# A change to a kernel

A Trainium2 kernel in raw Bass. Each change is traced through the code before it is run; then its result is given, and at the end why.

## The inputs

From the reference program:

~~~python
kernel_name = 'mk_cond_resid_d1_seqx_r4_355262'
_drawn_inputs = setup_inputs
def setup_inputs(seed: int=0):
    np.random.seed(seed)
    _w = jnp.asarray
    def _rec_inputs():
        import jax
        import jax.numpy as jnp
        _rk = jax.random.key(seed)
        x = -0.000125 + 0.9999 * jax.random.normal(jax.random.fold_in(_rk, 1), (8, 512, 256), jnp.float32)
        _lenS = 512 - jax.random.randint(jax.random.fold_in(_rk, 7), (8,), 0, max(1, 512 // 4) + 1, jnp.int32)
        _lenS2 = 512 - jax.random.randint(jax.random.fold_in(_rk, 8), (8,), 0, max(1, 512 // 4) + 1, jnp.int32)
        cond_1024 = -0.00493535 + 1.00056 * jax.random.normal(jax.random.fold_in(_rk, 11), (8, 256), jnp.float32)
        return (x, cond_1024)
    x, cond_1024 = _rec_inputs()
    def _L0_cond_setup():
        import jax, jax.numpy as jnp
        import numpy as np
        import math
        N, T, D, H = (64, 128, 256, 256)
        def lstm_forward(x, h0, Wx, Wh, b):
            Hd = h0.shape[1]
            xW = jnp.einsum('ntd,dg->ntg', x, Wx) + b
            c0 = jnp.zeros_like(h0)
            def step(carry, xw_t):
                prev_h, prev_c = carry
                a = xw_t + prev_h @ Wh
                i = jax.nn.sigmoid(a[:, :Hd])
                f = jax.nn.sigmoid(a[:, Hd:2 * Hd])
                o = jax.nn.sigmoid(a[:, 2 * Hd:3 * Hd])
                g = jnp.tanh(a[:, 3 * Hd:])
                next_c = f * prev_c + i * g
                next_h = o * jnp.tanh(next_c)
                return ((next_h, next_c), next_h)
            (_, _), hs = jax.lax.scan(step, (h0, c0), jnp.swapaxes(xW, 0, 1))
            return jnp.swapaxes(hs, 0, 1)
        key = jax.random.key(seed)
        k1, k2, k3, k4 = jax.random.split(key, 4)
        x = jax.random.normal(k1, (N, T, D), dtype=jnp.float32)
        h0 = jax.random.normal(k2, (N, H), dtype=jnp.float32)
        Wx = jax.random.normal(k3, (D, 4 * H), dtype=jnp.float32) / math.sqrt(D)
        Wh = jax.random.normal(k4, (H, 4 * H), dtype=jnp.float32) / math.sqrt(H)
        b = jnp.zeros((4 * H,), dtype=jnp.float32)
        return {'x': x, 'h0': h0, 'Wx': Wx, 'Wh': Wh, 'b': b}
    _L0_cond_all = _L0_cond_setup()
    _L0_cond_in = {k: v for k, v in _L0_cond_all.items() if k in ('Wx', 'Wh', 'b')}
    del _L0_cond_all
    return {'x': x, 'cond_1024': cond_1024, 'L0_cond_Wx': _L0_cond_in['Wx'], 'L0_cond_Wh': _L0_cond_in['Wh'], 'L0_cond_b': _L0_cond_in['b']}
def setup_inputs(seed=0):
    import zlib
    import numpy as np
    out = dict(_drawn_inputs(seed))
    spreads = {'L0_cond_b': (0.0, 0.1)}
    factors = {}
    for name, (base, spread) in spreads.items():
        noise = np.random.default_rng([zlib.crc32(name.encode()), seed]).standard_normal(out[name].shape)
        drawn = base * np.exp(spread * noise) if base else spread * noise
        out[name] = jnp.asarray(drawn.astype(out[name].dtype))
    for name, factor in factors.items():
        out[name] = (out[name] * factor).astype(out[name].dtype)
    return out
~~~

## The kernel

This version passes the check below.

~~~python
import concourse.bass as bass
from concourse import mybir
from contextlib import ExitStack
def lstm_residual(nc, x, h0, Wx, Wh, b, out):
    fp32 = mybir.dt.float32
    bf16 = mybir.dt.bfloat16
    ALU = mybir.AluOpType
    ACT = mybir.ActivationFunctionType
    AX = mybir.AxisListType
    N, T, D = x.shape
    HID = h0.shape[1]
    P = 128
    KD = D // P
    C = HID // P
    G = 4
    REF_GATE = [3, 1, 0, 2]
    PARTS = 3
    TS = 16
    COLS = TS * N
    HALVES = 2
    STEPS = TS * HALVES
    TURNS = T // STEPS
    GROUPS = T // TS
    TILES = C * G
    PIECES = 2
    PS = TS // PIECES
    LOADS = G * PARTS
    EARLY = 7
    ctx = ExitStack()
    with ctx:
        def sb(name, shape, dt=fp32):
            return ctx.enter_context(nc.sbuf_tensor(name, shape, dt))
        def ps(name, shape, dt=fp32):
            return ctx.enter_context(nc.psum_tensor(name, shape, dt))
        def sem(name):
            return ctx.enter_context(nc.semaphore(name))
        wx = sb("wx", [P, KD, G * HID])
        wh = sb("wh", [P, C, G * HID])
        wh_rest = sb("wh_rest", [P, C, G * HID])
        wh_part = [sb(f"wh_part{p}", [P, C, G * HID], bf16) for p in range(PARTS)]
        bias_raw = sb("bias_raw", [P, TILES])
        bias = sb("bias", [P, TILES])
        ident = sb("ident", [P, P])
        ident_bf = sb("ident_bf", [P, P], bf16)
        x_rows = [sb(f"x_rows{h}", [COLS, D]) for h in range(HALVES)]
        xT = [sb(f"xT{h}", [P, KD, COLS]) for h in range(HALVES)]
        XZ = [sb(f"XZ{h}", [P, PARTS * TILES * COLS]) for h in range(HALVES)]
        h0_rows = sb("h0_rows", [N, HID])
        H = [sb(f"H{h}", [P, C * PARTS * COLS]) for h in range(HALVES)]
        H0 = sb("H_init", [P, C * PARTS * N])
        halves = sb("halves", [P, C, PS * N])
        h_half = [sb(f"h_half{p}", [P, C, PS * N]) for p in range(PIECES)]
        yT = sb("yT", [P, C, COLS])
        y_rows = sb("y_rows", [COLS, D])
        X = [[sb(f"X{p}{c}", [P, 1 + G, N]) for c in range(C)] for p in range(2)]
        FI = [sb(f"FI{c}", [P, 2, N]) for c in range(C)]
        Z = [[ps(f"Z{p}{c}", [P, 512]) for c in range(C)] for p in range(2)]
        XP = [ps(f"XP{p}", [P, 512]) for p in range(2)]
        xT_ps = ps("xT_ps", [P, 512])
        y_ps = ps("y_ps", [P, 512])
        SUMS = slice(PARTS * G * N, (PARTS + 1) * G * N)
        TANH_C = slice(SUMS.stop, SUMS.stop + N)
        wx_in = sem("wx_in")
        wh_in = sem("wh_in")
        bias_in = sem("bias_in")
        h0_in = sem("h0_in")
        x_in = [sem(f"x_in{h}") for h in range(HALVES)]
        consts_made = sem("consts_made")
        ident_bf_made = sem("ident_bf_made")
        bias_made = sem("bias_made")
        wh_split = sem("wh_split")
        h0_T = sem("h0_T")
        h0_copied = sem("h0_copied")
        H0_split = sem("H0_split")
        xT_made = sem("xT_made")
        xT_copied = sem("xT_copied")
        xp_made = sem("xp_made")
        xp_copied = sem("xp_copied")
        xz_rest = sem("xz_rest")
        z_done = [sem(f"z_done{c}") for c in range(C)]
        summed = [sem(f"summed{c}") for c in range(C)]
        gates_done = [sem(f"gates_done{c}") for c in range(C)]
        fi_done = [sem(f"fi_done{c}") for c in range(C)]
        S_done = [sem(f"S_done{c}") for c in range(C)]
        tanh_done = [sem(f"tanh_done{c}") for c in range(C)]
        H_done = [sem(f"H_done{c}") for c in range(C)]
        rest_done = [sem(f"rest_done{c}") for c in range(C)]
        state_done = [sem(f"state_done{c}") for c in range(C)]
        half_done = sem("half_done")
        yT_done = sem("yT_done")
        y_made = sem("y_made")
        y_copied = sem("y_copied")
        y_out = sem("y_out")
        H_val = [t[:, :].rearrange("q (c p t n) -> q c p t n", c=C, p=PARTS, t=TS) for t in H]
        H_up = [t[:, :].bitcast(bf16).rearrange("q (c p t n u) -> q c p t n u", c=C, p=PARTS, t=TS, u=2) for t in H]
        H0_val = H0[:, :].rearrange("q (p c n) -> q p c n", c=C, p=PARTS)
        H0_up = H0[:, :].bitcast(bf16).rearrange("q (p c n u) -> q p c n u", c=C, p=PARTS, u=2)
        XZ_val = [t[:, :].rearrange("q (p j t) -> q p j t", p=PARTS, j=TILES) for t in XZ]
        XZ_up = [t[:, :].bitcast(bf16).rearrange("q (p j t u) -> q p j t u", p=PARTS, j=TILES, u=2) for t in XZ]
        def gate_w(w, k, g, c):
            at = REF_GATE[g] * HID + c * P
            return w[:, k, at:at + P]
        MMS = TILES * KD
        def proj_step(m):
            return 1 + m * 12 // MMS
        block = ctx.enter_context(nc.Block())
        def turns(eng, body):
            body(0, True, False)
            with eng.Fori(1, TURNS - 1) as i:
                body(i, False, False)
            body(TURNS - 1, False, True)
        @block.sync
        def _(sp):
            def load_x(i, half):
                t0 = i * STEPS + half * TS
                src = x[:, bass.ds(t0, TS), :].rearrange("n t d -> t n d")
                sp.dma_start(x_rows[half][:, :], src).then_inc(x_in[half], 16)
            def store_y(t0):
                dst = out[:, bass.ds(t0, TS), :].rearrange("n t d -> t n d")
                sp.dma_start(dst, y_rows[:, :]).then_inc(y_out, 16)
            sp.dma_start(h0_rows[:, :], h0).then_inc(h0_in, 16)
            load_x(0, 0)
            sp.dma_start(wx[:, :, :], Wx.rearrange("(k p) n -> p k n", p=P)).then_inc(wx_in, 16)
            for g in range(G):
                for c in range(C):
                    at = REF_GATE[g] * HID + c * P
                    j = c * G + g
                    sp.dma_start(bias_raw[:, j:j + 1], b[at:at + P].rearrange("(p a) -> p a", a=1)).then_inc(bias_in, 16)
            load_x(0, 1)
            def body(i, first, last):
                for half in range(HALVES):
                    g = i * HALVES + half
                    if not last:
                        sp.wait_ge(xT_made, g + 1)
                        load_x(i + 1, half)
                    if not (first and half == 0):
                        sp.wait_ge(y_copied, g)
                        store_y(i * STEPS + half * TS - TS)
            turns(sp, body)
            sp.wait_ge(y_copied, GROUPS)
            store_y(T - TS)
            sp.wait_ge(y_out, 16 * GROUPS)
        @block.gpsimd
        def _(pool):
            nc.gpsimd.memset(ident[:, :], 0.0).then_inc(consts_made, 1)
            nc.gpsimd.memset(halves[:, :, :], 0.5).then_inc(consts_made, 1)
            pool.wait_ge(consts_made, 2)
            nc.gpsimd.affine_select(out=ident[:, :], in_=ident[:, :], compare_op=ALU.not_equal, fill=1.0, base=0,
                                    pattern=[[-1, P]], channel_multiplier=1).then_inc(consts_made, 1)
            def split_xz(g, half, j0, j1):
                lot = j0 // (j1 - j0)
                lots = TILES // (j1 - j0)
                pool.wait_ge(xp_copied, g * TILES + j1)
                for p in range(1, PARTS):
                    if p > 1:
                        pool.wait_ge(xz_rest, (g * lots + lot) * (PARTS - 1) + p - 1)
                    nc.gpsimd.tensor_tensor(XZ_val[half][:, p, j0:j1, :], XZ_val[half][:, p - 1, j0:j1, :],
                                            XZ_up[half][:, p - 1, j0:j1, :, 1], ALU.subtract).then_inc(xz_rest, 1)
            def residual(g, half, piece):
                done = g * TS + (piece + 1) * PS
                for c in range(C):
                    pool.wait_ge(H_done[c], done)
                if not (isinstance(g, int) and g == 0):
                    pool.wait_ge(y_made, g)
                pool.wait_ge(xT_copied, g + 1)
                s0, s1 = piece * PS, (piece + 1) * PS
                nc.gpsimd.tensor_tensor(h_half[piece][:, :, :], H_val[half][:, :, 0, s0:s1, :].rearrange("q c t n -> q c (t n)"),
                                        halves[:, :, :], ALU.mult).then_inc(half_done, 1)
                pool.wait_ge(half_done, g * PIECES + piece + 1)
                nc.gpsimd.tensor_tensor(yT[:, :, s0 * N:s1 * N], h_half[piece][:, :, :], xT[half][:, :, s0 * N:s1 * N],
                                        ALU.add).then_inc(yT_done, 1)
            for j in range(0, TILES, 2):
                split_xz(0, 0, j, j + 2)
            def body(i, first, last):
                for half in range(HALVES):
                    g = i * HALVES + half
                    more = not (last and half == 1)
                    if not (first and half == 0):
                        residual(g - 1, 1 - half, 1)
                    for j in range(0, TILES // 2, 2):
                        if more:
                            split_xz(g + 1, 1 - half, j, j + 2)
                    residual(g, half, 0)
                    for j in range(TILES // 2, TILES, 2):
                        if more:
                            split_xz(g + 1, 1 - half, j, j + 2)
            turns(pool, body)
            residual(GROUPS - 1, 1, 1)
        @block.scalar
        def _(act):
            act.dma_start(wh[:, :, :], Wh.rearrange("(k p) n -> p k n", p=P)).then_inc(wh_in, 16)
            def copy_xT(g, half):
                act.wait_ge(xT_made, g + 1)
                if not isinstance(g, int) or g >= 2:
                    act.wait_ge(yT_done, (g - 1) * PIECES)
                nc.scalar.activation(xT[half][:, :, :].rearrange("p k c -> p (k c)"), xT_ps[:, 0:KD * COLS],
                                     ACT.Copy).then_inc(xT_copied, 1)
            def copy_xp(g, half, j):
                act.wait_ge(xp_made, g * TILES + j + 1)
                nc.scalar.activation(XZ_val[half][:, 0, j, :], XP[j % 2][:, 0:COLS], ACT.Identity,
                                     bias=bias[:, j:j + 1], scale=1.0 if j % G == 0 else 0.5).then_inc(xp_copied, 1)
            def copy_y(g):
                act.wait_ge(y_made, g + 1)
                if not (isinstance(g, int) and g == 0):
                    act.wait_ge(y_out, 16 * g)
                nc.scalar.activation(y_rows[:, :], y_ps[:, 0:D], ACT.Copy).then_inc(y_copied, 1)
            act.wait_ge(h0_T, 1)
            nc.scalar.activation(H0[:, 0:C * N], y_ps[:, 0:C * N], ACT.Copy, scale=2.0).then_inc(h0_copied, 1)
            copy_xT(0, 0)
            act.wait_ge(bias_made, 2)
            for j in range(TILES):
                copy_xp(0, 0, j)
            def step(t, s):
                par = s % 2
                for c in range(C):
                    act.wait_ge(summed[c], t + 1)
                    nc.scalar.activation(X[par][c][:, 1:1 + G, :].rearrange("q g n -> q (g n)"),
                                         Z[par][c][:, SUMS],
                                         ACT.Tanh).then_inc(gates_done[c], 1)
                for c in range(C):
                    act.wait_ge(S_done[c], t + 2)
                    nc.scalar.activation(Z[par][c][:, TANH_C], X[1 - par][c][:, 0, :], ACT.Tanh,
                                         scale=0.5).then_inc(tanh_done[c], 1)
            def body(i, first, last):
                for half in range(HALVES):
                    g = i * HALVES + half
                    more = not (last and half == 1)
                    for s in range(TS):
                        step(i * STEPS + half * TS + s, s)
                        if s == 0 and more:
                            copy_xT(g + 1, 1 - half)
                        if s == 2 and not (first and half == 0):
                            copy_y(g - 1)
                        for j in range(TILES):
                            if more and proj_step(KD * j + KD - 1) + 1 == s:
                                copy_xp(g + 1, 1 - half, j)
            turns(act, body)
            copy_y(GROUPS - 1)
        @block.vector
        def _(dve):
            for c in range(C):
                nc.vector.memset(X[0][c][:, 0, :], 0.0).then_inc(S_done[c], 1)
            dve.wait_ge(consts_made, 3)
            nc.vector.tensor_copy(ident_bf[:, :], ident[:, :]).then_inc(ident_bf_made, 1)
            dve.wait_ge(bias_in, 16 * TILES)
            nc.vector.tensor_scalar(bias[:, :], bias_raw[:, :], 0.5, None, ALU.mult).then_inc(bias_made, 1)
            dve.wait_ge(bias_made, 1)
            nc.vector.tensor_copy(bias[:, 0:TILES:G], bias_raw[:, 0:TILES:G]).then_inc(bias_made, 1)
            dve.wait_ge(wh_in, 16)
            sig = slice(0, 3 * HID)
            tan = slice(3 * HID, 4 * HID)
            nc.vector.tensor_scalar(wh[:, :, sig], wh[:, :, sig], 0.25, None, ALU.mult).then_inc(wh_split, 1)
            nc.vector.tensor_scalar(wh[:, :, tan], wh[:, :, tan], 0.5, None, ALU.mult).then_inc(wh_split, 1)
            dve.wait_ge(wh_split, 2)
            nc.vector.tensor_copy(wh_part[0][:, :, :], wh[:, :, :]).then_inc(wh_split, 1)
            dve.wait_ge(wh_split, 3)
            nc.vector.tensor_tensor(wh_rest[:, :, :], wh[:, :, :], wh_part[0][:, :, :],
                                    ALU.subtract).then_inc(wh_split, 1)
            dve.wait_ge(wh_split, 4)
            nc.vector.tensor_copy(wh_part[1][:, :, :], wh_rest[:, :, :]).then_inc(wh_split, 1)
            dve.wait_ge(wh_split, 5)
            nc.vector.tensor_tensor(wh_part[2][:, :, :], wh_rest[:, :, :], wh_part[1][:, :, :],
                                    ALU.subtract).then_inc(wh_split, 1)
            dve.wait_ge(h0_copied, 1)
            for p in range(1, PARTS):
                if p > 1:
                    dve.wait_ge(H0_split, p - 1)
                nc.vector.tensor_tensor(H0_val[:, p, :, :], H0_val[:, p - 1, :, :], H0_up[:, p - 1, :, :, 1],
                                        ALU.subtract).then_inc(H0_split, 1)
            def add_parts(t, s, c):
                z = Z[s % 2][c]
                dve.wait_ge(z_done[c], t + 1)
                nc.vector.tensor_reduce(z[:, SUMS],
                                        z[:, 0:PARTS * G * N].rearrange("q (p m) -> q m p", p=PARTS),
                                        axis=AX.X, op=ALU.add).then_inc(summed[c], 1)
            def products(t, s, c):
                now = X[s % 2][c]
                dve.wait_ge(gates_done[c], t + 1)
                nc.vector.scalar_tensor_tensor(out=FI[c][:, :, :], in0=now[:, 2:4, :], scalar=1.0,
                                               in1=now[:, 0:2, :], op0=ALU.add, op1=ALU.mult).then_inc(fi_done[c], 1)
            def cell(t, s, c):
                dve.wait_ge(fi_done[c], t + 1)
                nc.vector.scalar_tensor_tensor(out=X[1 - s % 2][c][:, 0, :], in0=FI[c][:, 0, :], scalar=0.5,
                                               in1=FI[c][:, 1, :], op0=ALU.mult, op1=ALU.add).then_inc(S_done[c], 1)
            def state(t, half, s, c):
                dve.wait_ge(tanh_done[c], t + 1)
                nc.vector.scalar_tensor_tensor(out=H_val[half][:, c, 0, s, :], in0=X[s % 2][c][:, 4, :], scalar=1.0,
                                               in1=Z[s % 2][c][:, TANH_C], op0=ALU.add, op1=ALU.mult).then_inc(H_done[c], 1)
            def rest(t, half, s, c, p, before, after):
                dve.wait_ge(before, t + 1)
                nc.vector.tensor_tensor(H_val[half][:, c, p + 1, s, :], H_val[half][:, c, p, s, :],
                                        H_up[half][:, c, p, s, :, 1], ALU.subtract).then_inc(after, 1)
            def step(t, half, s):
                add_parts(t, s, 0)
                products(t, s, 0)
                add_parts(t, s, 1)
                cell(t, s, 0)
                products(t, s, 1)
                state(t, half, s, 0)
                cell(t, s, 1)
                rest(t, half, s, 0, 0, H_done[0], rest_done[0])
                rest(t, half, s, 0, 1, rest_done[0], state_done[0])
                state(t, half, s, 1)
                rest(t, half, s, 1, 0, H_done[1], rest_done[1])
                rest(t, half, s, 1, 1, rest_done[1], state_done[1])
            def body(i, first, last):
                for half in range(HALVES):
                    if not first:
                        dve.wait_ge(half_done, (i * HALVES + half - 1) * PIECES)
                    for s in range(TS):
                        step(i * STEPS + half * TS + s, half, s)
            turns(dve, body)
        @block.tensor
        def _(pe):
            def transpose_x(g, half, i):
                pe.wait_ge(x_in[half], 16 * (i + 1))
                if not (isinstance(g, int) and g == 0):
                    pe.wait_ge(xT_copied, g)
                for k in range(KD):
                    last = nc.tensor.transpose(xT_ps[:, k * COLS:(k + 1) * COLS], x_rows[half][:, k * P:(k + 1) * P],
                                               ident[:, :])
                last.then_inc(xT_made, 1)
            def project(g, half, m):
                j, k = divmod(m, KD)
                if m == 0:
                    pe.wait_ge(xT_copied, g + 1)
                if k == 0 and not (isinstance(g, int) and g == 0 and j < 2):
                    pe.wait_ge(xp_copied, g * TILES + j - 1)
                mm = nc.tensor.matmul(XP[j % 2][:, 0:COLS], gate_w(wx, k, j % G, j // G), xT[half][:, k, :],
                                      start=k == 0, stop=k == KD - 1)
                if k == KD - 1:
                    mm.then_inc(xp_made, 1)
            def transpose_y(g):
                pe.wait_ge(yT_done, (g + 1) * PIECES)
                if not (isinstance(g, int) and g == 0):
                    pe.wait_ge(y_copied, g)
                for c in range(C):
                    last = nc.tensor.transpose(y_ps[:, c * P:(c + 1) * P], yT[:, c, :], ident[:, :])
                last.then_inc(y_made, 1)
            def open_step(g, half, s):
                if s == 0:
                    pe.wait_ge(xz_rest, (g + 1) * (TILES // 2) * (PARTS - 1))
                for c in range(C):
                    nc.tensor.matmul(Z[s % 2][c][:, 0:PARTS * G * N], ident_bf[:, :],
                                     XZ_up[half][:, :, c * G:(c + 1) * G, s * N:(s + 1) * N, 1],
                                     start=True, stop=False, skip_group_check=True)
            def recur(s, k, c, first, end, moving, last_k):
                z = Z[s % 2][c][:, 0:PARTS * G * N].rearrange("q (p g n) -> q p g n", p=PARTS, g=G)
                for n in range(first, end):
                    g, part = divmod(n, PARTS)
                    mm = nc.tensor.matmul(z[:, :, g, :], gate_w(wh_part[part], k, g, c), moving, start=False,
                                          stop=last_k, skip_group_check=True)
                if last_k:
                    mm.then_inc(z_done[c], 1)
            pe.wait_ge(consts_made, 3)
            pe.wait_ge(h0_in, 16)
            for c in range(C):
                mm = nc.tensor.transpose(y_ps[:, c * N:(c + 1) * N], h0_rows[:, c * P:(c + 1) * P], ident[0:N, 0:N])
            mm.then_inc(h0_T, 1)
            transpose_x(0, 0, 0)
            pe.wait_ge(wx_in, 16)
            for m in range(MMS):
                project(0, 0, m)
            pe.wait_ge(ident_bf_made, 1)
            open_step(0, 0, 0)
            pe.wait_ge(wh_split, 6)
            def body(i, first, last):
                for half in range(HALVES):
                    g = i * HALVES + half
                    more = not (last and half == 1)
                    for s in range(TS):
                        t = i * STEPS + half * TS + s
                        start = first and half == 0 and s == 0
                        if start:
                            moving = [H0_up[:, :, k, :, 1] for k in range(C)]
                        elif s == 0:
                            moving = [H_up[1 - half][:, k, :, TS - 1, :, 1] for k in range(C)]
                        else:
                            moving = [H_up[half][:, k, :, s - 1, :, 1] for k in range(C)]
                        if start:
                            pe.wait_ge(H0_split, PARTS - 1)
                        else:
                            pe.wait_ge(state_done[0], t)
                        recur(s, 0, 0, 0, LOADS, moving[0], False)
                        recur(s, 0, 1, 0, EARLY, moving[0], False)
                        if not start:
                            pe.wait_ge(state_done[1], t)
                        recur(s, 1, 0, 0, LOADS, moving[1], True)
                        recur(s, 0, 1, EARLY, LOADS, moving[0], False)
                        recur(s, 1, 1, 0, LOADS, moving[1], True)
                        if s < TS - 1:
                            open_step(g, half, s + 1)
                        elif more:
                            open_step(g + 1, 1 - half, 0)
                        if s == 0 and more:
                            transpose_x(g + 1, 1 - half, i + half)
                        if s == 1 and not (first and half == 0):
                            transpose_y(g - 1)
                        for m in range(MMS):
                            if more and proj_step(m) == s:
                                project(g + 1, 1 - half, m)
            turns(pe, body)
            transpose_y(GROUPS - 1)
_INS = ["x", "cond_1024", "L0_cond_Wx", "L0_cond_Wh", "L0_cond_b"]
_OUT = ((8, 512, 256), "float32")
def kernel(**inputs):
    import numpy as _np
    import concourse.bacc as _bacc
    from concourse import mybir as _mybir
    from concourse.bass_utils import run_bass_kernel_spmd as _run
    nc = _bacc.Bacc("TRN2", target_bir_lowering=False, num_devices=1)
    arrays, args = {}, []
    for name in _INS:
        a = _np.ascontiguousarray(inputs[name])
        arrays[f"in_{name}"] = a
        args.append(nc.dram_tensor(f"in_{name}", a.shape, _mybir.dt.from_np(a.dtype), kind="ExternalInput").ap())
    args.append(nc.dram_tensor("out_0", _OUT[0], _mybir.dt.from_np(_np.dtype(_OUT[1])), kind="ExternalOutput").ap())
    lstm_residual(nc, *args)
    r = _run(nc, [arrays], core_ids=[0])
    return r.results[0]["out_0"]
~~~

## The check

Each version is built for the chip and then run in the instruction-level simulator with its race detector on. The run must end, and the outputs must be finite and agree with the reference within bounds. A version can fail by a data race, a semaphore race, a deadlock, NaN or inf, wrong values, a read of memory that it has not written, or a refusal by the build. The simulator fills memory that was never written with NaN and refuses most reads of bytes that still belong to an earlier tile.

## Change 1, to the kernel above

~~~diff
--- before.py
+++ after.py
@@ -24,8 +24,9 @@
     TILES = C * G
     PIECES = 2
     PS = TS // PIECES
-    LOADS = G * PARTS
-    EARLY = 7
+    FIRST = G - 1
+    LOADS = FIRST * PARTS
+    EARLY = 5
     ctx = ExitStack()
     with ctx:
         def sb(name, shape, dt=fp32):
@@ -54,12 +55,15 @@
         y_rows = sb("y_rows", [COLS, D])
         X = [[sb(f"X{p}{c}", [P, 1 + G, N]) for c in range(C)] for p in range(2)]
         FI = [sb(f"FI{c}", [P, 2, N]) for c in range(C)]
+        o_sum = [sb(f"o_sum{c}", [P, N]) for c in range(C)]
         Z = [[ps(f"Z{p}{c}", [P, 512]) for c in range(C)] for p in range(2)]
-        XP = [ps(f"XP{p}", [P, 512]) for p in range(2)]
-        xT_ps = ps("xT_ps", [P, 512])
-        y_ps = ps("y_ps", [P, 512])
-        SUMS = slice(PARTS * G * N, (PARTS + 1) * G * N)
+        ZO = [ps(f"ZO{c}", [P, 512]) for c in range(C)]
+        XP = ps("XP", [P, 512])
+        T_ps = ps("T_ps", [P, 512])
+        ZCOLS = slice(0, PARTS * FIRST * N)
+        SUMS = slice(ZCOLS.stop, ZCOLS.stop + FIRST * N)
         TANH_C = slice(SUMS.stop, SUMS.stop + N)
+        OCOLS = slice(0, PARTS * N)
         wx_in = sem("wx_in")
         wh_in = sem("wh_in")
         bias_in = sem("bias_in")
@@ -78,6 +82,9 @@
         xp_copied = sem("xp_copied")
         xz_rest = sem("xz_rest")
         z_done = [sem(f"z_done{c}") for c in range(C)]
+        o_done = [sem(f"o_done{c}") for c in range(C)]
+        o_summed = [sem(f"o_summed{c}") for c in range(C)]
+        o_tanh = [sem(f"o_tanh{c}") for c in range(C)]
         summed = [sem(f"summed{c}") for c in range(C)]
         gates_done = [sem(f"gates_done{c}") for c in range(C)]
         fi_done = [sem(f"fi_done{c}") for c in range(C)]
@@ -100,9 +107,7 @@
         def gate_w(w, k, g, c):
             at = REF_GATE[g] * HID + c * P
             return w[:, k, at:at + P]
-        MMS = TILES * KD
-        def proj_step(m):
-            return 1 + m * 12 // MMS
+        PROJ = 2
         block = ctx.enter_context(nc.Block())
         def turns(eng, body):
             body(0, True, False)
@@ -193,19 +198,19 @@
                 act.wait_ge(xT_made, g + 1)
                 if not isinstance(g, int) or g >= 2:
                     act.wait_ge(yT_done, (g - 1) * PIECES)
-                nc.scalar.activation(xT[half][:, :, :].rearrange("p k c -> p (k c)"), xT_ps[:, 0:KD * COLS],
+                nc.scalar.activation(xT[half][:, :, :].rearrange("p k c -> p (k c)"), T_ps[:, 0:KD * COLS],
                                      ACT.Copy).then_inc(xT_copied, 1)
             def copy_xp(g, half, j):
                 act.wait_ge(xp_made, g * TILES + j + 1)
-                nc.scalar.activation(XZ_val[half][:, 0, j, :], XP[j % 2][:, 0:COLS], ACT.Identity,
+                nc.scalar.activation(XZ_val[half][:, 0, j, :], XP[:, 0:COLS], ACT.Identity,
                                      bias=bias[:, j:j + 1], scale=1.0 if j % G == 0 else 0.5).then_inc(xp_copied, 1)
             def copy_y(g):
                 act.wait_ge(y_made, g + 1)
                 if not (isinstance(g, int) and g == 0):
                     act.wait_ge(y_out, 16 * g)
-                nc.scalar.activation(y_rows[:, :], y_ps[:, 0:D], ACT.Copy).then_inc(y_copied, 1)
+                nc.scalar.activation(y_rows[:, :], T_ps[:, 0:D], ACT.Copy).then_inc(y_copied, 1)
             act.wait_ge(h0_T, 1)
-            nc.scalar.activation(H0[:, 0:C * N], y_ps[:, 0:C * N], ACT.Copy, scale=2.0).then_inc(h0_copied, 1)
+            nc.scalar.activation(H0[:, 0:C * N], T_ps[:, 0:C * N], ACT.Copy, scale=2.0).then_inc(h0_copied, 1)
             copy_xT(0, 0)
             act.wait_ge(bias_made, 2)
             for j in range(TILES):
@@ -214,10 +219,12 @@
                 par = s % 2
                 for c in range(C):
                     act.wait_ge(summed[c], t + 1)
-                    nc.scalar.activation(X[par][c][:, 1:1 + G, :].rearrange("q g n -> q (g n)"),
+                    nc.scalar.activation(X[par][c][:, 1:G, :].rearrange("q g n -> q (g n)"),
                                          Z[par][c][:, SUMS],
                                          ACT.Tanh).then_inc(gates_done[c], 1)
                 for c in range(C):
+                    act.wait_ge(o_summed[c], t + 1)
+                    nc.scalar.activation(X[par][c][:, G, :], o_sum[c][:, :], ACT.Tanh).then_inc(o_tanh[c], 1)
                     act.wait_ge(S_done[c], t + 2)
                     nc.scalar.activation(Z[par][c][:, TANH_C], X[1 - par][c][:, 0, :], ACT.Tanh,
                                          scale=0.5).then_inc(tanh_done[c], 1)
@@ -232,7 +239,7 @@
                         if s == 2 and not (first and half == 0):
                             copy_y(g - 1)
                         for j in range(TILES):
-                            if more and proj_step(KD * j + KD - 1) + 1 == s:
+                            if more and s == PROJ + j:
                                 copy_xp(g + 1, 1 - half, j)
             turns(act, body)
             copy_y(GROUPS - 1)
@@ -270,9 +277,12 @@
             def add_parts(t, s, c):
                 z = Z[s % 2][c]
                 dve.wait_ge(z_done[c], t + 1)
-                nc.vector.tensor_reduce(z[:, SUMS],
-                                        z[:, 0:PARTS * G * N].rearrange("q (p m) -> q m p", p=PARTS),
+                nc.vector.tensor_reduce(z[:, SUMS], z[:, ZCOLS].rearrange("q (p m) -> q m p", p=PARTS),
                                         axis=AX.X, op=ALU.add).then_inc(summed[c], 1)
+            def add_o_parts(t, c):
+                dve.wait_ge(o_done[c], t + 1)
+                nc.vector.tensor_reduce(o_sum[c][:, :], ZO[c][:, OCOLS].rearrange("q (p m) -> q m p", p=PARTS),
+                                        axis=AX.X, op=ALU.add).then_inc(o_summed[c], 1)
             def products(t, s, c):
                 now = X[s % 2][c]
                 dve.wait_ge(gates_done[c], t + 1)
@@ -283,6 +293,7 @@
                 nc.vector.scalar_tensor_tensor(out=X[1 - s % 2][c][:, 0, :], in0=FI[c][:, 0, :], scalar=0.5,
                                                in1=FI[c][:, 1, :], op0=ALU.mult, op1=ALU.add).then_inc(S_done[c], 1)
             def state(t, half, s, c):
+                dve.wait_ge(o_tanh[c], t + 1)
                 dve.wait_ge(tanh_done[c], t + 1)
                 nc.vector.scalar_tensor_tensor(out=H_val[half][:, c, 0, s, :], in0=X[s % 2][c][:, 4, :], scalar=1.0,
                                                in1=Z[s % 2][c][:, TANH_C], op0=ALU.add, op1=ALU.mult).then_inc(H_done[c], 1)
@@ -292,15 +303,17 @@
                                         H_up[half][:, c, p, s, :, 1], ALU.subtract).then_inc(after, 1)
             def step(t, half, s):
                 add_parts(t, s, 0)
+                add_parts(t, s, 1)
                 products(t, s, 0)
-                add_parts(t, s, 1)
+                add_o_parts(t, 0)
                 cell(t, s, 0)
                 products(t, s, 1)
+                add_o_parts(t, 1)
+                cell(t, s, 1)
                 state(t, half, s, 0)
-                cell(t, s, 1)
                 rest(t, half, s, 0, 0, H_done[0], rest_done[0])
+                state(t, half, s, 1)
                 rest(t, half, s, 0, 1, rest_done[0], state_done[0])
-                state(t, half, s, 1)
                 rest(t, half, s, 1, 0, H_done[1], rest_done[1])
                 rest(t, half, s, 1, 1, rest_done[1], state_done[1])
             def body(i, first, last):
@@ -316,53 +329,70 @@
                 pe.wait_ge(x_in[half], 16 * (i + 1))
                 if not (isinstance(g, int) and g == 0):
                     pe.wait_ge(xT_copied, g)
+                    if not isinstance(g, int) or g > 1:
+                        pe.wait_ge(y_copied, g - 1)
                 for k in range(KD):
-                    last = nc.tensor.transpose(xT_ps[:, k * COLS:(k + 1) * COLS], x_rows[half][:, k * P:(k + 1) * P],
+                    last = nc.tensor.transpose(T_ps[:, k * COLS:(k + 1) * COLS], x_rows[half][:, k * P:(k + 1) * P],
                                                ident[:, :])
                 last.then_inc(xT_made, 1)
-            def project(g, half, m):
-                j, k = divmod(m, KD)
-                if m == 0:
+            def project(g, half, j):
+                if j == 0:
                     pe.wait_ge(xT_copied, g + 1)
-                if k == 0 and not (isinstance(g, int) and g == 0 and j < 2):
-                    pe.wait_ge(xp_copied, g * TILES + j - 1)
-                mm = nc.tensor.matmul(XP[j % 2][:, 0:COLS], gate_w(wx, k, j % G, j // G), xT[half][:, k, :],
-                                      start=k == 0, stop=k == KD - 1)
-                if k == KD - 1:
-                    mm.then_inc(xp_made, 1)
-            def transpose_y(g):
+                if not (isinstance(g, int) and g == 0 and j == 0):
+                    pe.wait_ge(xp_copied, g * TILES + j)
+                for k in range(KD):
+                    mm = nc.tensor.matmul(XP[:, 0:COLS], gate_w(wx, k, j % G, j // G), xT[half][:, k, :],
+                                          start=k == 0, stop=k == KD - 1)
+                mm.then_inc(xp_made, 1)
+            def transpose_y(g, with_x=True):
                 pe.wait_ge(yT_done, (g + 1) * PIECES)
                 if not (isinstance(g, int) and g == 0):
                     pe.wait_ge(y_copied, g)
-                for c in range(C):
-                    last = nc.tensor.transpose(y_ps[:, c * P:(c + 1) * P], yT[:, c, :], ident[:, :])
+                pe.wait_ge(xT_copied, g + 3 if with_x else GROUPS)
+                for c in range(C):
+                    last = nc.tensor.transpose(T_ps[:, c * P:(c + 1) * P], yT[:, c, :], ident[:, :])
                 last.then_inc(y_made, 1)
             def open_step(g, half, s):
                 if s == 0:
                     pe.wait_ge(xz_rest, (g + 1) * (TILES // 2) * (PARTS - 1))
                 for c in range(C):
-                    nc.tensor.matmul(Z[s % 2][c][:, 0:PARTS * G * N], ident_bf[:, :],
-                                     XZ_up[half][:, :, c * G:(c + 1) * G, s * N:(s + 1) * N, 1],
+                    nc.tensor.matmul(Z[s % 2][c][:, ZCOLS], ident_bf[:, :],
+                                     XZ_up[half][:, :, c * G:c * G + FIRST, s * N:(s + 1) * N, 1],
+                                     start=True, stop=False, skip_group_check=True)
+            def open_o(t, half, s, any_before):
+                for c in range(C):
+                    if any_before:
+                        pe.wait_ge(o_summed[c], t)
+                    nc.tensor.matmul(ZO[c][:, OCOLS], ident_bf[:, :],
+                                     XZ_up[half][:, :, c * G + FIRST, s * N:(s + 1) * N, 1],
                                      start=True, stop=False, skip_group_check=True)
             def recur(s, k, c, first, end, moving, last_k):
-                z = Z[s % 2][c][:, 0:PARTS * G * N].rearrange("q (p g n) -> q p g n", p=PARTS, g=G)
+                z = Z[s % 2][c][:, ZCOLS].rearrange("q (p g n) -> q p g n", p=PARTS, g=FIRST)
                 for n in range(first, end):
                     g, part = divmod(n, PARTS)
                     mm = nc.tensor.matmul(z[:, :, g, :], gate_w(wh_part[part], k, g, c), moving, start=False,
                                           stop=last_k, skip_group_check=True)
                 if last_k:
                     mm.then_inc(z_done[c], 1)
+            def recur_o(c, moving):
+                z = ZO[c][:, OCOLS].rearrange("q (p n) -> q p n", p=PARTS)
+                for k in range(C):
+                    for part in wh_part:
+                        mm = nc.tensor.matmul(z, gate_w(part, k, FIRST, c), moving[k], start=False,
+                                              stop=k == C - 1, skip_group_check=True)
+                mm.then_inc(o_done[c], 1)
             pe.wait_ge(consts_made, 3)
             pe.wait_ge(h0_in, 16)
             for c in range(C):
-                mm = nc.tensor.transpose(y_ps[:, c * N:(c + 1) * N], h0_rows[:, c * P:(c + 1) * P], ident[0:N, 0:N])
+                mm = nc.tensor.transpose(T_ps[:, c * N:(c + 1) * N], h0_rows[:, c * P:(c + 1) * P], ident[0:N, 0:N])
             mm.then_inc(h0_T, 1)
             transpose_x(0, 0, 0)
             pe.wait_ge(wx_in, 16)
-            for m in range(MMS):
-                project(0, 0, m)
+            for j in range(TILES):
+                project(0, 0, j)
             pe.wait_ge(ident_bf_made, 1)
             open_step(0, 0, 0)
+            open_o(0, 0, 0, False)
             pe.wait_ge(wh_split, 6)
             def body(i, first, last):
                 for half in range(HALVES):
@@ -388,6 +418,8 @@
                         recur(s, 1, 0, 0, LOADS, moving[1], True)
                         recur(s, 0, 1, EARLY, LOADS, moving[0], False)
                         recur(s, 1, 1, 0, LOADS, moving[1], True)
+                        for c in range(C):
+                            recur_o(c, moving)
                         if s < TS - 1:
                             open_step(g, half, s + 1)
                         elif more:
@@ -395,12 +427,16 @@
                         if s == 0 and more:
                             transpose_x(g + 1, 1 - half, i + half)
                         if s == 1 and not (first and half == 0):
-                            transpose_y(g - 1)
-                        for m in range(MMS):
-                            if more and proj_step(m) == s:
-                                project(g + 1, 1 - half, m)
+                            transpose_y(g - 1, more)
+                        for j in range(TILES):
+                            if more and s == PROJ + j:
+                                project(g + 1, 1 - half, j)
+                        if s < TS - 1:
+                            open_o(t + 1, half, s + 1, True)
+                        elif more:
+                            open_o(t + 1, 1 - half, 0, True)
             turns(pe, body)
-            transpose_y(GROUPS - 1)
+            transpose_y(GROUPS - 1, False)
 _INS = ["x", "cond_1024", "L0_cond_Wx", "L0_cond_Wh", "L0_cond_b"]
 _OUT = ((8, 512, 256), "float32")
 def kernel(**inputs):
~~~

### Trace

1. Diff, hunk by hunk.
 - Constants: `FIRST=3`, `LOADS=9`, `EARLY=5`.
 - Buffers: SBUF `o_sum{c}` [128,8] is new. PSUM gains `ZO{c}`, `XP` shrinks from two banks to one, and `xT_ps` and `y_ps` merge into `T_ps`. `ZCOLS`=0:72, `SUMS`=72:96, `TANH_C`=96:104, `OCOLS`=0:24.
 - Semaphores: `o_done`, `o_summed`, `o_tanh`, per c.
 - `proj_step` becomes `PROJ = 2`.
 - ACT: `copy_xT`, `copy_y` and the H0 copy read `T_ps`; `copy_xp` reads the single `XP`; tanh is split into X[1:4] and X[4].
 - DVE: `add_o_parts` is new, `state` gains a wait, the step is reordered.
 - PE: `transpose_x` and `transpose_y` gain waits; `project` is per j; `open_o` and `recur_o` are new; prologue and body call them.

2. PSUM space. Z takes 4 banks, ZO 2, XP 1 and T_ps 1: 8 of 8, since each [128,512] fp32 tensor is one 2 KiB bank. It fits. `o_sum` adds 64 bytes per partition to SBUF.

3. Gate indices. `REF_GATE = [3,1,0,2]` puts o at g=3=`FIRST`. `X[par][c][:, 1:G, :]` receives 24 columns g,f,i from `SUMS`; slot 4 receives o. `products` reads slots 0:4 and `state` reads slot 4, which is consistent. `divmod(n, PARTS)` for n 0..8 gives g 0..2, and `recur_o` covers g=3 with 3 parts × 2 k. All 12 weight parts per k are still covered.

4. Accumulation in ZO. `open_o` issues start=True over columns 0:24, then `recur_o` uses start=False on the same columns. Only one group is open per bank. The next start waits `o_summed[c]` at t; the call passes t+1, so step t's reduce is complete. Closed.

5. DVE/ACT order in a step. DVE: add0, add1, products0, add_o0, cell0, products1, add_o1, cell1, state0. ACT: summed0, summed1, then o_summed0, S_done0, o_summed1, S_done1. Each ACT wait is met by a DVE instruction whose own waits need only earlier ACT work. No cycle. Is `o_sum[c]` rewritten while ACT reads it? `state` waits `o_tanh[c]` at t+1 before DVE reaches step t+1, so that write is ordered.

6. Single XP. `project(j)` waits `xp_copied` at g*8+j, so the preceding copy is complete. In the loop, project j runs at s=2+j (2..9) and ACT's `copy_xp` j also comes at s=2+j. `split_xz` for j 4..7 comes after `residual(g, half, 0)`, which needs H_done only through s=7. `open_step(g+1)` at s=15 waits 8 more increments of `xz_rest`, which can arrive. Closed.

7. T_ps in the prologue. Who touches it first? PE writes T_ps[:, 0:16] with h0 and increments `h0_T`. ACT: `act.wait_ge(h0_T, 1)`, then `nc.scalar.activation(H0[:, 0:C * N], T_ps[:, 0:C * N], ...)` increments `h0_copied`. PE next runs `transpose_x(0, 0, 0)`, which writes T_ps columns 0:256. Its waits: `x_in[0]` at 16, and nothing more, because `if not (isinstance(g, int) and g == 0)` skips the others at g=0.
 Does `x_in` order the ACT copy before this write? It comes from `load_x(0, 0)`, which sync issues without any wait on ACT. `h0_copied` is waited on only by DVE (`dve.wait_ge(h0_copied, 1)`), and PE has consumed no DVE semaphore after that point; `wh_split` comes later. So ACT's read of T_ps[:, 0:16] and PE's write of T_ps[:, 0:256] are unordered. They share bank, quadrants and bytes. The old code had `y_ps` and `xT_ps` apart, so the pair did not exist. The Trainium skill's PSUM page says two engines on one bank and quadrant at once collide, and that the chip does not arbitrate. This race lies in the first instructions of the run.

8. T_ps in the loop. In group 0, s=0: `transpose_x(1)` waits xT_copied 1, and its y wait is skipped. In group 1, s=0: the call is `transpose_x(2)`, inside which g=2, so `pe.wait_ge(y_copied, g - 1)` waits for 1. `y_copied` rises only in `copy_y`, which waits `y_made` at 1, which only `transpose_y(0)` raises. PE issues that in group 1 at s=1, behind the blocked s=0 wait. Could ACT supply the count otherwise? The H0 copy increments `h0_copied`, not `y_copied`. So PE cannot pass group 1, s=0. A middle trip repeats it: in group g, y_copied g is demanded before `transpose_y(g-1)`. A certain hang, but only after step 16 of the recurrence.

9. `transpose_y(g-1, more)`: for y group 0 it waits xT_copied 3, that is x groups 0..2, which agrees with x(2) being issued just before. In the last group `more` is false and the count is GROUPS=32, which is reachable. Closed on its own, though step 8 blocks the way to it.

10. Weighing. Two faults stand. The prologue overwrite of T_ps with no wait on `h0_copied` is an unordered pair on every schedule, met within the first transposes. The `y_copied` wait in `transpose_x(2)` is a cycle PE reaches only in group 1. A detector that goes by ordering should report the first pair before the run reaches the hang. If the detector flagged only accesses that coincide in time, the x load might arrive late enough to hide the race, and the hang would be the result. The forecast is a data race on T_ps, with deadlock as the alternative.

Verdict before the run: it fails with a data race (chance of passing: 2 in 100).

### Result

The version failed with a data race.

~~~text
PsumBankConflict: PSUM bank conflict (core 0): PE WRITE(T_ps) and the earlier Activation READ(T_ps) both use PSUM bank 7, partitions 0-31, and nothing orders them: the earlier instruction is Activation instruction #2 and engine PE is only synchronized with Activation instructions through #0.
Prior Instruction I-425 : ACT Activation wait:S[h0_T]>=1 out=[dt.float32@H_init_set:[[48, 128], [1, 16]]] in=[dt.float32@T_ps_set:[[512, 128], [1, 16]], 0, 2, 0] func=ActivationFunctionType.Copy  update:S[h0_copied]++1
Current Instruction I-4834 :  PE Matmult wait:S[x_in0]>=16 out=[dt.float32@T_ps_set:[[512, 128], [1, 128]]] in=[dt.float32@ident_set:[[128, 128], [1, 128]], dt.float32@x_rows0_set:[[256, 128], [1, 128]]] start_tensor_calc=True stop_tensor_calc=True is_transpose=True tile_size=(128, 128) tile_position=(0, 0) 
~~~

## Trying a fix

Step 7 found this pair: the message's Activation instruction #2 is the `H0` copy of `T_ps`, and its PE transpose waits only `x_in0` at 16. PE needs `h0_copied` at 1 there. Step 8's unreachable `y_copied` count is mended too: group g of `transpose_x` needs g - 2.

~~~diff
--- before.py
+++ after.py
@@ -330,6 +330,6 @@
                 if not (isinstance(g, int) and g == 0):
                     pe.wait_ge(xT_copied, g)
-                    if not isinstance(g, int) or g > 1:
-                        pe.wait_ge(y_copied, g - 1)
+                    if not isinstance(g, int) or g > 2:
+                        pe.wait_ge(y_copied, g - 2)
                 for k in range(KD):
                     last = nc.tensor.transpose(T_ps[:, k * COLS:(k + 1) * COLS], x_rows[half][:, k * P:(k + 1) * P],
@@ -387,4 +387,5 @@
                 mm = nc.tensor.transpose(T_ps[:, c * N:(c + 1) * N], h0_rows[:, c * P:(c + 1) * P], ident[0:N, 0:N])
             mm.then_inc(h0_T, 1)
+            pe.wait_ge(h0_copied, 1)
             transpose_x(0, 0, 0)
             pe.wait_ge(wx_in, 16)
~~~

The `H0` copy waits only on `h0_T`, raised earlier by PE, so the new wait closes the race without a cycle. Before `transpose_x(g)`, PE has issued y groups 0..g-3, whose copies give exactly g - 2; the symbolic calls start at g = 3. ACT makes those copies in the previous group at s=2. No space is added. The split o gate's later waits and bank uses remain the risk; counted through, they close. Chance of passing: 90 in 100.

The patched version passed the check.

The run confirms that the two hunks together pass; neither was tested alone, and the patched version was not run on a chip. The patch cures both faults and keeps the change whole. It gives up the overlap of the H0 copy with the first x transpose, which sharing `T_ps` forces. Transposing h0 into `XP` would also do: `project(0, 0, 0)` waits `xT_copied` at 1, which ACT raises after that copy.

## Why change 1 failed

The deciding rule comes from the message and the Trainium skill's PSUM page: accesses to one bank and quadrant by two engines must be ordered. Before the change `y_ps` and `xT_ps` were separate banks. On a chip nothing orders the pair either; if they coincide, that page gives a collision error and wrong reads, and an early overwrite would corrupt `H0`. The hang's rule: a wait's count must be reachable without work its own engine issues later.

The trace in hindsight. Step 7 decided it: it named the pair that the message shows. The result settles step 10's doubt about which fault is reported first: the bank conflict. The hang of step 8 was not reached; the code supports it, and the patched version lacks it, because `transpose_x(2)` no longer waits on `y_copied` and later calls ask for one copy fewer.

To carry over. When two PSUM tensors are merged into one bank, list every reader of each old tensor, prologue included, and find the wait that holds the next writer behind it. Then check that each new wait's count can be reached without work that the waiting engine issues after the wait, whether that work raises the count itself or another engine needs it to raise the count.
